# A change to a kernel

A Trainium2 kernel in raw Bass. Each change is traced through the code before it is run; then its result is given, and at the end why.

## The inputs

From the reference program:

~~~python
kernel_name = 'mk_xattn_ffn_d2_seqx_r4_265fa9'
~~~

The reference program's inputs, by name, type and shape:

~~~text
x: float32 [2, 1024, 256]
ctx_1024: float32 [2, 77, 256]
itok_BxS_0_511: int32 [2, 1024]
L0_xattn_Wq: float32 [256, 256]
L0_xattn_bq: float32 [256]
L0_xattn_Wk: float32 [256, 256]
L0_xattn_bk: float32 [256]
L0_xattn_Wv: float32 [256, 256]
L0_xattn_bv: float32 [256]
L0_xattn_Wo: float32 [256, 256]
L0_xattn_bo: float32 [256]
L0_ffn_gate_w: float32 [256, 8]
L0_ffn_gate_b: float32 [8]
L0_ffn_w1: float32 [8, 256, 256]
L0_ffn_b1: float32 [8, 256]
L0_ffn_w2: float32 [8, 256, 256]
L0_ffn_b2: float32 [8, 256]
L0_ffn_w3: float32 [8, 256, 256]
L0_ffn_b3: float32 [8, 256]
L1_xattn_w_kv_comp: float32 [256, 64]
L1_xattn_w_q_down: float32 [256, 96]
L1_xattn_w_q_up: float32 [96, 1024]
L1_xattn_w_q_rope: float32 [96, 1024]
L1_xattn_w_k_up: float32 [64, 1024]
L1_xattn_w_k_rope: float32 [64, 64]
L1_xattn_w_v_up: float32 [64, 1024]
L1_xattn_w_out: float32 [1024, 256]
L1_ffn_Wg: float32 [256, 8]
L1_ffn_We: float32 [8, 256, 256]
L1_ffn_be: float32 [8, 256]
~~~

## The kernel

This version passes the check below. Parts that the changes do not touch are left out, as marked.

~~~python
import numpy as np
import concourse.bass as bass
from concourse import mybir
from contextlib import ExitStack
P = 128
B = 2
S = 1024
D = 256
DK = D // P
TPB = S // P
NT = B * TPB
LK = 77
H = 16
HC = H // 2
UK = HC * LK
NJ = -(-UK // P)
HD = D // H
E = 8
# ... lines 19 to 21 left out
NL = 3
TOP = 2
NCH = (TOP * B * S + E * (P - 1)) // P
NSTR = 3
NIT = NCH // NSTR
STEPS = NL * NSTR
RING = 4
DQ = 96
# ... lines 30 to 35 stand in the diff
VW1 = HD + 1
def rows(j):
    return min(P, UK - P * j)
# ... lines 39 to 41 left out
def v_unit(q):
    return q // (2 * NJ), q // NJ % 2, q % NJ
def bcast(ap, axis, n):
    u = ap.unsqueeze(axis)
    shape = list(u.shape)
    shape[axis] = n
    return u.broadcast_to(shape)
def build(nc, io):
# ... lines 50 to 55 left out
    with ExitStack() as st:
        def sb(name, shape, dt=F32):
            return st.enter_context(nc.sbuf_tensor(name, shape, dt))
        def sem(name):
            return st.enter_context(nc.semaphore(name))
        ps = st.enter_context(nc.psum_tensor("ps", [P, 8, 512], F32))
# ... lines 62 to 65 left out
        xs = sb("xs", [P, 2, D])
        mv = sb("mv", [P, B, TPB, 2])
        rstd = sb("rstd", [P, B, TPB])
        epsv = sb("epsv", [P, B, TPB])
        power = sb("power", [P, B, TPB])
# ... lines 71 to 82 stand in the diff
        early = ExitStack()
# ... lines 84 to 90 stand in the diff
        knT = vw[:].rearrange("p b c j d -> p (b c j d)")[:, 0:NP2 * B * LK].rearrange("p (q b k) -> p q b k", q=NP2, b=B)
        room = b0[:].rearrange("p e l d -> p (e l d)")
        at = [0]
# ... lines 94 to 96 left out
        wkup = carve(H * RD)[0:DC]
        wvup = carve(H * RD)[0:DC]
        wqupT = carve(NP2 * DQ).rearrange("p (q c) -> p q c", q=NP2)
        wout = carve(NP2 * D).rearrange("p (q d) -> p q d", q=NP2)
        wkvc = carve(DK * DC).rearrange("p (k c) -> p k c", k=DK)
        wkr = carve(2 * 2 * RD).rearrange("p (v r) -> p v r", v=2)[0:DC]
# ... lines 103 to 108 stand in the diff
        wq = sb("wq", [P, DK, D])
        wk = sb("wk", [P, DK, D])
        wv = sb("wv", [P, DK, D])
# ... lines 112 to 117 left out
        vmask = sb("vmask", [P, NJ, HC])
# ... lines 119 to 122 left out
        vbd = sb("vbd", [P, B, 2, NJ, HC, VW1])
        vtmp = sb("vtmp", [P, 2, 4, P])
        qT = sb("qT", [P, 2, 2, P])
        pr = sb("pr", [P, 2, HC, LK])
        prT = sb("prT", [P, 2, NJ, P])
        flat_prT = prT[:].rearrange("p c j q -> p (c j q)")
        VTMP = [vtmp[:, 0], vtmp[:, 1]] + [t.rearrange("p (q d) -> p q d", q=4) for t in (
            pr[:, 1].rearrange("p h k -> p (h k)")[:, 0:4 * P], flat_prT[:, 0:4 * P], flat_prT[:, 4 * P:8 * P])]
# ... lines 131 to 137 stand in the diff
        gmax = sb("gmax", [E, B])
        gsum = sb("gsum", [E, B])
# ... lines 140 to 145 left out
        prob2 = sb("prob2", [P, NT, E])
        cmp16 = sb("cmp16", [P, E, NT])
        nch = sb("nch", [P, E])
# ... lines 149 to 155 stand in the diff
        rowhot = sb("rowhot", [P, 2, 8, P])
        chhot = sb("chhot", [P, TOP * NT, NCH])
        payload = sb("payload", [P, TOP * NT, 2, NCH])
        xng = payload[:].rearrange("p t v c -> p (t v c)")[:, 0:RING * D].rearrange("p (r d) -> p r d", r=RING)
# ... lines 160 to 171 left out
        work0 = sb("work0", [P, NP2 * PAD])
        vbdT = work0[:].rearrange("p (q c) -> p q c", q=NP2)
        w_ = lambda q: work0[:, NSTR * D * q:NSTR * D * (q + 1)].rearrange("p (s d) -> p s d", s=NSTR)
        g0 = w_(0)
        hT = w_(1).rearrange("p s (k q) -> p s k q", k=DK)
# ... lines 177 to 192 stand in the diff
        WCOLS = NW // NT
        we = sb("we", [P, NW])
        we_hi = sb("we_hi", [P, NW], F32R)
# ... lines 196 to 202 stand in the diff
        psm = sb("psm", [P, 2, HC])
        wg = sb("wg", [P, DK, E])
# ... lines 205 to 228 left out
        OT = ps[:, 6, D:2 * D].rearrange("p (c q) -> p c q", c=2)
# ... lines 230 to 238 left out
        sA = {n: sem("a_" + n) for n in (
            "stats aggr rstd ones_ready kv_ps kv_sb kbd_ready vbd_ready ctxT_ps ctxT_sb rep_ready xn_ready xT_ps xT_sb q_ps "
            "q_ready s_ps max_done sub_done exp_done pta_ps ptb_ps pta_ev ptb_ev o_ps rsum_done on_ready oT_ps oT_sb out_ps "
            "x1_ready aggr2 stats2 xo_ready x1_kept stats_kept").split()}
        sB = {n: sem("b_" + n) for n in (
            "const rstd xn_ready xT_ps xT_sb lg_ps lg_sb chain gexp pT_ps ind_ps ind_sb rank_ps payload rowhot rowhot_used "
            "tok_ready route_ready tp_ps tp_sb l_ps l_sb y_ready v_ps vT_sb v_tp v_sb o_ps x2_ready stats aggr").split()}
# ... lines 246 to 252 stand in the diff
            "we_in we_hi we_lo hi lo scaled summed acc w_in aggr rstd xn_ready xT_ps xT_sb lg_ps chain diff exp gT_ps gT_sb "
            "be_ps e_ps chain2 y_ready").split()}
        written = [sem(f"d_written{u}") for u in range(2)]
        c_w = sem("c_w")
        def vw_parts(t, b):
            return t[:, b, :, 0:NJ - 1], t[0:rows(NJ - 1), b, :, NJ - 1]
        VBANK = (2, 3, 7)
        block = st.enter_context(nc.Block())
        def wait(eng, s, n):
            if not isinstance(n, int) or n > 0:
                eng.wait_ge(s, n)
# ... lines 264 to 278 left out
        def _(sp):
            sp.dma_start(ctx[:], io["ctx_1024"].rearrange("b k d -> k b d")).then_inc(c_in, 16)
            sp.dma_start(ident[:], io["c_ident"]).then_inc(c_in, 16)
            sp.dma_start(wk[:], io["L0_xattn_Wk"].rearrange("(k p) n -> p k n", p=P)).then_inc(k_in, 16)
            sp.dma_start(bk[:], io["L0_xattn_bk"]).then_inc(k_in, 16)
            sp.dma_start(kmask[:], io["c_kmask"]).then_inc(k_in, 16)
            sp.dma_start(wv[:], io["L0_xattn_Wv"].rearrange("(k p) n -> p k n", p=P)).then_inc(v_in, 16)
            sp.dma_start(bv[:], io["L0_xattn_bv"].partition_broadcast(P)).then_inc(v_in, 16)
            sp.dma_start(vmask[:], io["c_vmask"]).then_inc(v_in, 16)
            sp.dma_start(wq[:], io["L0_xattn_Wq"].rearrange("(k p) n -> p k n", p=P)).then_inc(q_in, 16)
            sp.dma_start(bq[:], io["L0_xattn_bq"]).then_inc(q_in, 16)
            sp.dma_start(wo[:], io["L0_xattn_Wo"].rearrange("(k p) n -> p k n", p=P)).then_inc(q_in, 16)
            sp.dma_start(bo[:], io["L0_xattn_bo"].partition_broadcast(P)).then_inc(q_in, 16)
            sp.dma_start(gw[:], io["L0_ffn_gate_w"].rearrange("(k p) e -> p k e", p=P)).then_inc(g_in, 16)
            sp.dma_start(gb[:], io["L0_ffn_gate_b"]).then_inc(g_in, 16)
            for l, n in enumerate(("L0_ffn_w1", "L0_ffn_w2", "L0_ffn_w3")):
                for k in range(DK):
                    sp.dma_start(w0[:, :, l, k, :], io[n][:, P * k:P * k + P, :].rearrange("e p o -> p e o")).then_inc(w0_in, 16)
            for dst, n in ((wkup, "L1_xattn_w_k_up"), (wvup, "L1_xattn_w_v_up"), (wqupT, "L1_xattn_w_q_up"), (trig[:], "c_trig"),
                           (seg_i[:], "itok_BxS_0_511"), (krt, "c_ktrig"), (iok[:], "c_iok")):
                sp.dma_start(dst, io[n]).then_inc(c_w, 16)
            sp.dma_start(wout, io["L1_xattn_w_out"].rearrange("(q p) n -> p q n", p=P)).then_inc(c_w, 16)
# ... lines 301 to 309 stand in the diff
                sp.dma_start(wkr[:, 1, RD * a + half:RD * a + RD], io["L1_xattn_w_k_rope"][:, 0:half]).then_inc(c_w, 16)
            sp.wait_ge(sA["x1_ready"], NT)
            for dst, n in ((tri, "c_tri"), (ones, "c_ones"), (iot, "c_iota"), (rev8, "c_rev8"), (tri8, "c_tri8"), (tokid, "c_tokid")):
                sp.dma_start(dst[:], io[n]).then_inc(sB["const"], 16)
            for n in range(NT):
                b, j = tile_at(0, n)
# ... lines 316 to 322 stand in the diff
            for k in range(DK):
                sp.dma_start(by_k(we)[:, k, :].rearrange("p (e d) -> p e d", e=E), io["L1_ffn_We"][:, P * k:P * k + P, :].rearrange("e p d -> p e d")).then_inc(sD["we_in"], 16)
            sp.wait_ge(sB["x2_ready"], NT // 2)
            sp.dma_start(wg[:], io["L1_ffn_Wg"].rearrange("(k p) e -> p k e", p=P)).then_inc(sD["w_in"], 16)
            sp.dma_start(be[:], io["L1_ffn_be"]).then_inc(sD["w_in"], 16)
            sp.dma_start(iot8[:], io["c_iota"][:, 0:E]).then_inc(sD["w_in"], 16)
            for n in range(NT):
                b, j = tile_at(0, n)
                sp.wait_ge(sD["y_ready"], n + 1)
                sp.dma_start(io["out"][b, P * j:P * j + P, :], y[:, b, :]).then_inc(written[b], 16)
            for b in range(B):
                sp.wait_ge(written[b], 16 * TPB)
        @block.gpsimd
        def _(pool):
# ... lines 337 to 340 left out
            nc.gpsimd.tensor_tensor(rstd[:], mv[:, :, :, 1], epsv[:], ALU.add).then_inc(sA["rstd"], 1)
# ... lines 342 to 353 left out
            def body(i, u):
                if live(i, u):
                    b, j = tile_at(i, u)
                    jj = bass.ds(j, 1)
                    wait(pool, sA["xn_ready"], 2 * i + u + 1)
                    nc.gpsimd.tensor_tensor(x[:, b, jj, :].squeeze(1), x[:, b, jj, :].squeeze(1), bo[:], ALU.add).then_inc(sA["xo_ready"], 1)
            pipeline(pool, body)
            pool.wait_ge(sA["stats_kept"], NT)
            nc.gpsimd.memset(work0[:], 0.0).then_inc(sC["zero"], 1)
            pool.wait_ge(sA["aggr2"], NT)
# ... lines 364 to 375 stand in the diff
            pool.wait_ge(sC["vw_ps"], 2 * NJ)
            for c in range(NCH):
                it, s = c // NSTR, c % NSTR
                if it:
                    pool.wait_ge(sB["tp_ps"], NL * NSTR * (it - 1) + s + 1)
                pool.indirect_dma_start(out=g0[:, s, :], out_offset=None, in_=io["xn_dram"],
                                        in_offset=bass.IndirectOffsetOnAxis(ap=tok_i[:, c:c + 1], axis=0)).then_inc(gathered[s], 16)
            def rstd_of(done, s):
                pool.wait_ge(done, NT)
# ... lines 385 to 394 stand in the diff
            pool.wait_ge(sB["aggr"], NT // 2)
            nc.gpsimd.tensor_tensor(rstd[:], mv[:, :, :, 1], epsv[:], ALU.add).then_inc(sC["rstd"], 1)
            pool.wait_ge(sC["rstd"], 1)
            nc.gpsimd.tensor_tensor(rstd[:], rstd[:], power[:], ALU.pow).then_inc(sC["rstd"], 1)
            def body(i, u):
                n = 2 * i + u
                def norm(m, c):
                    wait(pool, sC["rsum_done"], 2 * m + c + 1)
                    nc.gpsimd.tensor_tensor(pc[:, c], pc[:, c], bcast(psm[:, c], 2, LK), ALU.mult).then_inc(sC["norm_done"], 1)
                def sub(m, c):
                    wait(pool, sC["max_done"], 2 * m + c + 1)
                    nc.gpsimd.tensor_tensor(pc[:, c], pc[:, c], bcast(pmax[:, c], 2, LK), ALU.subtract).then_inc(sC["sub_done"], 1)
# ... lines 407 to 412 left out
                if live(i, u):
                    wait(pool, sD["we_hi"], n + 1)
                    cols = bass.ds(2 * WCOLS * i + WCOLS * u, WCOLS)
                    nc.gpsimd.tensor_tensor(we_lo[:, cols], we[:, cols], we_hi[:, cols], ALU.subtract).then_inc(sD["we_lo"], 1)
            pipeline(pool, body)
            rstd_of(sD["aggr"], sD["rstd"])
            def split_tile(i, s):
                m = 2 * i + s
                wait(pool, sD["hi"], m + 1)
                wait(pool, sD["e_ps"], 4 * m - 4)
                nc.gpsimd.tensor_tensor(xlo[:, s % 2], xnT[:, s % 2], xhi[:, s % 2], ALU.subtract).then_inc(sD["lo"], 1)
            def body(i, u):
# ... lines 425 to 427 left out
                if live(i, u):
                    wait(pool, sD["scaled"], n + 1)
                    wait(pool, sD["y_ready"], n - 1)
                    nc.gpsimd.tensor_tensor(part[:, u, 0], part[:, u, 0], part[:, u, 1], ALU.add).then_inc(sD["summed"], 1)
# ... lines 432 to 434 left out
        def _(act):
            for g in range(2):
                for b in range(B):
                    act.dma_start(x[:, b, 4 * g:4 * g + 4, :], io["x"][b, 512 * g:512 * g + 512, :].rearrange("(j p) d -> p j d", p=P)).then_inc(x_in[g], 16)
# ... lines 439 to 444 left out
            def evac_xT(i, s):
# ... lines 446 to 448 left out
                nc.scalar.activation(xnT[:, s % 2], XT, ACT.Copy).then_inc(sA["xT_sb"], 1)
# ... lines 450 to 458 left out
            def body(i, u):
# ... lines 460 to 462 left out
                def weights(c):
                    wait(act, sA["pta_ps"], 2 * n + c + 1)
                    wait(act, sA["o_ps"], n)
                    nc.scalar.activation(prT[:, c, 0:3, :], PTA, ACT.Copy).then_inc(sA["pta_ev"], 1)
                    wait(act, sA["ptb_ps"], 2 * n + c + 1)
                    nc.scalar.activation(prT[:, c, 3, :], PTB[:, 0], ACT.Copy)
                    nc.scalar.activation(prT[0:rows(4), c, 4, :], PTB[0:rows(4), 1], ACT.Copy).then_inc(sA["ptb_ev"], 1)
# ... lines 470 to 472 left out
                if live(i, u):
                    weights(0)
# ... lines 475 to 481 stand in the diff
                    exponentials(0)
                if live(i, u):
# ... lines 484 to 489 left out
            def copies(ps_sem, k, dst, src, sb_sem, scale=1.0):
                act.wait_ge(ps_sem, k)
                nc.scalar.activation(dst, src, ACT.Copy, scale=scale).then_inc(sb_sem, 1)
            copies(sC["kvc_ps"], 1, kvcT, ps[0:DC, 7, 0:B * LK], sC["kvc_sb"])
# ... lines 494 to 496 left out
            def body(i):
                for r in range(RING):
# ... lines 499 to 501 left out
                    nc.scalar.activation(xnT[:, r % 2], ps[:, r, 0:D].rearrange("p (k q) -> p k q", k=DK), ACT.Copy).then_inc(sB["xT_sb"], 1)
# ... lines 503 to 505 left out
            for g in range(6):
                if g == 3:
                    act.wait_ge(sB["chain"], 3)
                    for b in range(B):
                        nc.scalar.activation(lg[:, b], lg[:, b], ACT.Exp, bias=gmax[:, b:b + 1], accum_out=gsum[:, b:b + 1]).then_inc(sB["gexp"], 1)
# ... lines 511 to 515 left out
            for b in range(B):
                if b:
                    act.wait_ge(sC["vw_ps"], NJ)
                act.wait_ge(sC["v_ps"], 3)
# ... lines 520 to 523 left out
                last.then_inc(sC["v_sb"], 1)
                for m in range(NJ):
                    act.wait_ge(sC["vw_ps"], NJ * b + m + 1)
# ... lines 527 to 534 left out
            def evac(it, k):
                l, s = k // NSTR, k % NSTR
                act.wait_ge(sB["tp_ps"], STEPS * it + k + 1)
                nc.scalar.activation(hT[:, s], ps[:, s, 0:D].rearrange("p (k q) -> p k q", k=DK),
                                     ACT.Relu if l else ACT.Copy).then_inc(sB["tp_sb"], 1)
            def outputs(it, s):
                act.wait_ge(sB["l_sb"], STEPS * it + STEPS - NSTR + s + 1)
                wait(act, sB["v_ps"], NSTR * (it - 1) + s + 1)
# ... lines 543 to 552 left out
                chunks(it)
            for s in range(1, NSTR):
                outputs(NIT - 1, s)
# ... lines 556 to 566 stand in the diff
                last.then_inc(sC["const_hi"], 1)
            def evac_xT(i, s):
                m = 2 * i + s
                wait(act, sC["xT_ps"], m + 1)
                nc.scalar.activation(xnT[:, s % 2], ps[:, 6, 0:D].rearrange("p (k q) -> p k q", k=DK), ACT.Copy).then_inc(sC["xT_sb"], 1)
            def evac_qc(i, s):
                m = 2 * i + s
# ... lines 574 to 579 stand in the diff
                n = 2 * i + u
                def weights(c):
                    wait(act, sC["pta_ps"], 2 * n + c + 1)
                    wait(act, sC["out_ps"], n)
                    nc.scalar.activation(pcT_hi[:, c, 0:3, :], PTA, ACT.Copy).then_inc(sC["pta_ev"], 1)
                    wait(act, sC["ptb_ps"], 2 * n + c + 1)
                    nc.scalar.activation(pcT_hi[:, c, 3, :], PTB[:, 0], ACT.Copy)
                    nc.scalar.activation(pcT_hi[0:rows(4), c, 4, :], PTB[0:rows(4), 1], ACT.Copy).then_inc(sC["ptb_ev"], 1)
# ... lines 588 to 602 left out
                if live(i, u):
                    cols = bass.ds(2 * WCOLS * i + WCOLS * u, WCOLS)
                    nc.scalar.activation(we_hi[:, cols], we[:, cols], ACT.Copy).then_inc(sD["we_hi"], 1)
            pipeline(act, body)
            def evac_xT(i, s):
# ... lines 608 to 610 left out
                wait(act, sD["lo"], m - 1)
                nc.scalar.activation(xnT[:, s % 2], ps[:, 4, 0:D].rearrange("p (k q) -> p k q", k=DK), ACT.Copy).then_inc(sD["xT_sb"], 1)
                wait(act, sD["xT_sb"], m + 1)
                wait(act, sD["e_ps"], 4 * m - 4)
                nc.scalar.activation(xhi[:, s % 2], xnT[:, s % 2], ACT.Copy).then_inc(sD["hi"], 1)
            evac_xT(0, 0)
            def body(i, u):
# ... lines 618 to 630 left out
                if live(i, u + 1):
                    wait(act, sD["gT_ps"], n + 2)
                    wait(act, sD["be_ps"], n)
                    nc.scalar.activation(gatesT[:, 1 - u, :], ps[0:E, 6, 0:P], ACT.Copy).then_inc(sD["gT_sb"], 1)
            pipeline(act, body)
        @block.vector
        def _(dve):
# ... lines 638 to 643 left out
            def normalise(i, s):
# ... lines 645 to 648 left out
                nc.vector.tensor_scalar(xn[:, b], x[:, b, jj, :], mv[:, b, jj, 0:1], rstd[:, b, jj],
                                        ALU.subtract, ALU.mult).then_inc(sA["xn_ready"], 1)
            def keep_stats(i, s):
                b, j = tile_at(i, s)
                nc.vector.tensor_copy(st_all[:, b, bass.ds(j, 1), :].squeeze(1), stats[:, b]).then_inc(sA["stats_kept"], 1)
# ... lines 654 to 691 left out
            def body(i, u):
# ... lines 693 to 696 left out
                def subtract(c):
                    wait(dve, sA["max_done"], 2 * n + 3 + c)
                    wait(dve, sA["ptb_ps"], 2 * n + 1 + c)
                    nc.vector.tensor_tensor(pr[:, c].rearrange("p (a h) k -> p a h k", a=2), S_(c),
                                            bcast(nmax[:, c].rearrange("p (a h) -> p a h", a=2), 3, LK),
                                            ALU.subtract).then_inc(sA["sub_done"], 1)
                if live(i, u - 1):
# ... lines 704 to 708 left out
                    nc.vector.tensor_tensor(on[:], O_[:, :, :, 0:HD], bcast(rsum[:], 3, HD), ALU.mult).then_inc(sA["on_ready"], 1)
# ... lines 710 to 717 left out
                if live(i, u - 1):
# ... lines 719 to 723 left out
                    nc.vector.tensor_tensor(xs[:, b], x[:, b, jj, :].squeeze(1), OUT, ALU.add).then_inc(sA["x1_ready"], 1)
                if live(i, u + 1):
                    subtract(1)
                if live(i, u - 1):
                    wait(dve, sA["x1_ready"], n)
                    wait(dve, sA["stats_kept"], n - 2)
                    nc.vector.bn_stats(stats[:, b], xs[:, b]).then_inc(sA["stats2"], 1)
                    nc.vector.tensor_copy(x[:, b, jj, :].squeeze(1), xs[:, b]).then_inc(sA["x1_kept"], 1)
# ... lines 732 to 738 left out
            links = [0]
            def then(ins):
# ... lines 741 to 747 stand in the diff
            then(nc.vector.tensor_scalar(seg[:, 1], seg[:, 0], 2.0, None, ALU.subtract))
            def normalise2(i, r):
                n = RING * i + r
                u, j = r % 2, (RING // 2) * i + r // 2
                jj = bass.ds(j, 1)
                wait(dve, sB["xT_ps"], n - RING + 1)
                wait(dve, stored[r], 16 * i)
                nc.vector.tensor_scalar(xng[:, r], x[:, u, jj, :], mv[:, u, jj, 0:1], rstd[:, u, jj],
                                        ALU.subtract, ALU.mult).then_inc(sB["xn_ready"], 1)
            def logits(i, r):
# ... lines 758 to 760 left out
                nc.vector.tensor_scalar(lg[:, u, bass.ds(P * j, P)], ps[0:E, 4 + u, 0:P], gb[:, 0:1], None, ALU.add).then_inc(sB["lg_sb"], 1)
# ... lines 762 to 782 left out
            src = prob
            for k in range(TOP):
# ... lines 785 to 789 left out
                if k == 0:
                    then(nc.vector.scalar_tensor_tensor(prob2[:], oneh[:, 0], -2.0, prob[:], ALU.mult, ALU.add))
                    src = prob2
            nc.vector.tensor_tensor(sel[:], oneh[:, 0], oneh[:, 1], ALU.add).then_inc(sB["route_ready"], 1)
# ... lines 794 to 819 left out
            for k in range(TOP):
                nc.vector.tensor_tensor(pay[:, k, :, 0, :], hot[:, k], bcast(tokid[:], 2, NCH), ALU.mult)
                nc.vector.tensor_tensor(pay[:, k, :, 1, :], hot[:, k], bcast(top[:, k], 2, NCH), ALU.mult).then_inc(sB["payload"], 1)
            for g in range(4):
# ... lines 824 to 826 left out
                nc.vector.tensor_tensor(rowhot[:, g % 2], bcast(rc[:, 0, a], 2, P), bcast(iot[:], 1, 8), ALU.is_equal).then_inc(sB["rowhot"], 1)
# ... lines 828 to 835 left out
            nc.vector.tensor_tensor(wexp[:], cmp8[:], bcast(wslot[:], 2, E), ALU.mult).then_inc(sB["route_ready"], 1)
# ... lines 837 to 839 left out
            def add_bias(it, k, e):
# ... lines 841 to 844 left out
                nc.vector.tensor_tensor(h0[:, s], ps[:, s, D:2 * D], b0[:, bass.ds(e, 1), l, :].squeeze(1), ALU.add).then_inc(sB["l_sb"], 1)
# ... lines 846 to 854 left out
            dve.wait_ge(sB["v_ps"], NCH)
            nc.vector.tensor_copy(vT[:], ps[:, 3:5, 0:E]).then_inc(sB["vT_sb"], 1)
            for m in range(NT // 2):
                b, j = 2 * m // TPB, 2 * m % TPB
                dve.wait_ge(sB["o_ps"], m + 1)
                nc.vector.tensor_tensor(x[:, b, j:j + 2, :], x[:, b, j:j + 2, :], ps[:, m % 4, :].rearrange("p (t d) -> p t d", t=2), ALU.add).then_inc(sB["x2_ready"], 1)
# ... lines 861 to 868 left out
            def normalise3(i, s):
                n = 2 * i + s
                b, j = tile_at(i, s)
                jj = bass.ds(j, 1)
                wait(dve, sC["xT_ps"], n - 1)
                nc.vector.tensor_scalar(xn[:, b], x[:, b, jj, :], mv[:, b, jj, 0:1], rstd[:, b, jj],
# ... lines 875 to 883 stand in the diff
            dve.wait_ge(sC["rstd"], 2)
            normalise3(0, 0)
            latents_lo(0, 0)
            def body(i, u):
                n = 2 * i + u
                def rotate(g):
# ... lines 890 to 897 stand in the diff
                    wait(dve, sC["s_ps"], m)
                    wait(dve, sC["ptb_ps"], m - 2)
                    nc.vector.tensor_tensor(pc[:, c].rearrange("p (a h) k -> p a h k", a=2), S_(c),
                                            negm[:, bass.ds(TPB * b + j, 1), :].unsqueeze(1).broadcast_to([P, 2, 4, LK]),
                                            ALU.add).then_inc(sC["mask_done"], 1)
                    wait(dve, sC["mask_done"], m)
                    nc.vector.tensor_reduce(pmax[:, c], pc[:, c], AX.X, ALU.max).then_inc(sC["max_done"], 1)
                def total(m, c):
# ... lines 906 to 908 left out
                    nc.vector.tensor_reduce(psm[:, c], pc[:, c], AX.X, ALU.add).then_inc(sC["sum_done"], 1)
                    wait(dve, sC["sum_done"], k)
                    nc.vector.reciprocal(psm[:, c], psm[:, c]).then_inc(sC["rsum_done"], 1)
                def weights_lo(c):
# ... lines 913 to 918 left out
                    nc.vector.tensor_tensor(pcT_lo[0:r, c, 4, :], PTB[0:r, 1], pcT_hi[0:r, c, 4, :], ALU.subtract).then_inc(sC["lo_done"], 1)
# ... lines 920 to 940 left out
                if live(i, u - 1):
# ... lines 942 to 945 left out
                    nc.vector.bn_stats(stats[:, bb], xs[:, bb]).then_inc(sC["stats"], 1)
                    nc.vector.tensor_copy(x[:, bb, jb, :].squeeze(1), xs[:, bb]).then_inc(sC["x_kept"], 1)
                if live(i, u):
# ... lines 949 to 953 left out
                    nc.vector.tensor_tensor(xs[:, b], x[:, b, jj, :].squeeze(1), ps[:, 7, 0:D], ALU.add).then_inc(sC["x_ready"], 1)
# ... lines 955 to 963 left out
            def normalise4(i, s):
# ... lines 965 to 968 left out
                nc.vector.tensor_scalar(xn[:, b], x[:, b, jj, :], mv[:, b, jj, 0:1], rstd[:, b, jj],
                                        ALU.subtract, ALU.mult).then_inc(sD["xn_ready"], 1)
# ... lines 971 to 973 left out
            def body(i, u):
# ... lines 975 to 982 left out
                def weigh(e):
                    if live(i, u):
# ... lines 985 to 987 left out
                        nc.vector.scalar_tensor_tensor(acc[:, u], ps[:, e // 2, D * (e % 2):D * (e % 2) + D], gates[:, u, e:e + 1], acc[:, u],
                                                       ALU.mult, ALU.add).then_inc(sD["acc"], 1)
# ... lines 990 to 1047 left out
        def _(pe):
# ... lines 1049 to 1071 left out
            def transpose_tile(i, s):
                m = 2 * i + s
                wait(pe, sA["xn_ready"], m + 1)
                wait(pe, sA["oT_sb"], m - 2)
# ... lines 1076 to 1089 left out
            def body(i, u):
# ... lines 1091 to 1129 left out
                if live(i, u - 1):
                    wait(pe, sA["oT_sb"], n)
                    for c in range(2):
                        last = nc.tensor.matmul(OUT, oT[:, c, :], wo[:, c, :], start=c == 0, stop=c == 1)
# ... lines 1134 to 1141 left out
                if live(i, u):
                    wait(pe, sA["x1_ready"], n)
                    apply_weights(0)
# ... lines 1145 to 1151 stand in the diff
            pe.wait_ge(sC["kvc_sb"], 1)
            for q in range(NP2):
                last = nc.tensor.matmul(ps[:, q // 3, (q % 3) * B * LK:(q % 3 + 1) * B * LK], wkup[:, P * q:P * q + P], kvcT, start=True, stop=True)
                if q % 3 == 2 or q == NP2 - 1:
                    last.then_inc(sC["kn_ps"], 1)
            for v in range(2):
                last = nc.tensor.matmul(ps[:, 3, v * B * LK:(v + 1) * B * LK], wkr[:, v, :], kvcT, start=True, stop=True)
            last.then_inc(sC["kr_ps"], 1)
            pe.wait_ge(g_in, 32)
            pe.wait_ge(sC["kn_sb"], 3)
            pe.wait_ge(sC["kr_sb"], 1)
# ... lines 1163 to 1190 left out
            for g in range(6):
                if g >= 2:
                    pe.wait_ge(sC["a_sb"], g - 1)
# ... lines 1194 to 1197 left out
                last.then_inc(sC["a_ps"], 1)
# ... lines 1199 to 1203 left out
            for q in range(NP2):
                last = nc.tensor.matmul(ps[:, VBANK[q // 3], (q % 3) * B * LK:(q % 3 + 1) * B * LK], wvup[:, P * q:P * q + P], kvcT, start=True, stop=True)
                if q % 3 == 2 or q == NP2 - 1:
                    last.then_inc(sC["v_ps"], 1)
# ... lines 1208 to 1215 left out
            def output_values(b):
                pe.wait_ge(sC["v_sb"], b + 1)
                for m in range(NJ):
                    if b == 0 and m < 2:
                        pe.wait_ge(sC["a_sb"], 6)
                    wait(pe, sC["vw_sb"], NJ * b + m - 1)
# ... lines 1222 to 1228 left out
                    last.then_inc(sC["vw_ps"], 1)
            def route(g):
                pe.wait_ge(sB["payload"], 2)
# ... lines 1232 to 1241 left out
            pe.wait_ge(sC["vw_sb"], 2 * NJ)
# ... lines 1243 to 1248 left out
            def values(it, s):
# ... lines 1250 to 1255 left out
                last.then_inc(sB["v_ps"], 1)
            def expert_of(it, s):
                return nc.tensor.value_load(ce_i[0:1, bass.ds(NSTR * it + s, 1)], min_val=0, max_val=E - 1)
            def transpose_step(it, k):
# ... lines 1260 to 1265 left out
                src = g0 if k < NSTR else h0
# ... lines 1267 to 1298 left out
            pe.wait_ge(sB["v_sb"], 1)
# ... lines 1300 to 1306 left out
            def transpose_tile(i, s):
                m = 2 * i + s
                wait(pe, sC["xn_ready"], m + 1)
                wait(pe, sC["rot_ready"], 4 * m)
                for k in range(DK):
                    last = nc.tensor.transpose(ps[:, 6, P * k:P * k + P], xn[:, s % 2, P * k:P * k + P], ident[:])
                last.then_inc(sC["xT_ps"], 1)
            def latents(i, s):
                wait(pe, sC["xT_sb"], 2 * i + s + 1)
                for k in range(DK):
                    last = nc.tensor.matmul(ps[0:DQ, 6, D:D + P], wqd[:, k, :], xnT[:, s % 2, k, :], start=k == 0, stop=k == DK - 1)
# ... lines 1318 to 1324 stand in the diff
                def transpose_weights(c):
                    flat = pc[:, c].rearrange("p h k -> p (h k)")
                    wait(pe, sC["norm_done"], 2 * n + c + 1)
                    wait(pe, sC["lo_done"], 2 * n + c)
# ... lines 1329 to 1333 left out
                def apply_weights(c):
                    wait(pe, sC["lo_done"], 2 * n + c + 1)
                    for j in range(NJ):
                        r = slice(0, rows(j))
                        for t, (a, w) in enumerate(((pcT_hi, vw_hi), (pcT_hi, vw_lo), (pcT_lo, vw_hi))):
                            last = nc.tensor.matmul(ps[:, 7, 0:D], a[r, c, j, :], w[r, u, c, j, :],
                                                    start=c == 0 and j == 0 and t == 0, stop=c == 1 and j == NJ - 1 and t == 2)
# ... lines 1341 to 1349 stand in the diff
                    for t, (q, w) in enumerate(((qc_hi, an_hi), (qc_hi, an_lo), (qc_lo, an_hi))):
                        nc.tensor.matmul(ps[:, g, 0:4 * LK], q[:, v, :], w[:, v, 4 * g:4 * g + 4, :].rearrange("p h k -> p (h k)"),
# ... lines 1352 to 1360 stand in the diff
                    wait(pe, sC["qlo"], n + 2)
                    project(0)
# ... lines 1363 to 1379 left out
                    transpose_tile(i, u + 2)
                if live(i, u + 1):
# ... lines 1382 to 1388 stand in the diff
                if live(i, u + 2):
                    latents(i, u + 2)
                if live(i, u):
# ... lines 1392 to 1395 left out
            pe.wait_ge(sC["lo_done"], 2 * NT)
# ... lines 1397 to 1407 left out
            def body(i, u):
                n = 2 * i + u
                v = 1 - u
                def experts(g):
# ... lines 1412 to 1415 left out
                    if g == 0:
                        wait(pe, sD["lo"], n + 1)
# ... lines 1418 to 1448 left out
def constants():
    import numpy as np
    f = np.float32
    row = np.arange(P)
    c = {"c_ident": np.eye(P, dtype=f)}
    c["c_tri"] = (row[:, None] < row[None]).astype(f)
    c["c_ones"] = np.ones((P, P), f)
    c["c_iota"] = np.tile(row.astype(f), (P, 1))
    c["c_rev8"] = np.tile(np.arange(E, 0, -1).astype(f), (P, 1))
    c["c_tri8"] = np.tile(np.tril(np.ones((E, E), f)), (P, 1, 1))
    c["c_tokid"] = (np.arange(NT)[None] * P + row[:, None]).astype(f)
    half = RD // 2
# ... lines 1461 to 1467 stand in the diff
    c["c_kmask"] = (row[:, None] // HD == np.arange(HC)[None]).astype(f)
    i = np.arange(NJ)[None, :] * P + row[:, None]
    c["c_vmask"] = ((i // LK)[:, :, None] == np.arange(HC)).astype(f)
    return c
def kernel(**inputs):
    import numpy as np
# ... lines 1474 to 1477 left out
    arrays, io = {}, {}
# ... lines 1479 to 1485 left out
    for name, a in data.items():
        arrays[f"in_{name}"] = a
        io[name] = nc.dram_tensor(f"in_{name}", a.shape, mb.dt.from_np(a.dtype), kind="ExternalInput").ap()
    io["out"] = nc.dram_tensor("out_0", (B, S, D), mb.dt.float32, kind="ExternalOutput").ap()
    io["xn_dram"] = nc.dram_tensor("xn_dram", (B * S, D), mb.dt.float32).ap()
# ... lines 1491 to 1493 left out
~~~

## The check

Each version is built for the chip and then run in the instruction-level simulator with its race detector on. The run must end, and the outputs must be finite and agree with the reference within bounds. A version can fail by a data race, a semaphore race, a deadlock, NaN or inf, wrong values, a read of memory that it has not written, or a refusal by the build. The simulator fills memory that was never written with NaN and refuses most reads of bytes that still belong to an earlier tile.

## Change 1, to the kernel above

~~~diff
--- before.py
+++ after.py
@@ -30,6 +30,7 @@
 DC = 64
 RD = 64
 NP2 = H // 2
+CW = 17
 SCALE = float(np.float32(1.0) / np.float32(np.sqrt(np.float32(2 * RD))))
 FMIN = float(np.finfo(np.float32).min)
 PAD = P + 2 * LK + P
@@ -71,12 +72,12 @@
         xn = sb("xn", [P, 2, D])
         xnT = sb("xnT", [P, 2, DK, P])
         wqd = sb("wqd", [P, DK, DQ])
-        trig = sb("trig", [P, S])
+        trig = sb("trig", [P, 2, S])
         negm = sb("negm", [P, NT, LK])
         seg_i = sb("seg_i", [P, NT], I32)
         seg = sb("seg", [P, 2, NT])
         iok = sb("iok", [P, LK])
-        kr2 = sb("kr2", [P, B, LK])
+        krbd = sb("krbd", [P, 2, B, 2, LK])
         gw = sb("gw", [P, DK, E])
         gb = sb("gb", [E, 1])
         ctxT = sb("ctxT", [P, DK, B, LK])
@@ -84,7 +85,7 @@
         def sb(name, shape, dt=F32):
             return early.enter_context(nc.sbuf_tensor(name, shape, dt))
         b0 = sb("b0", [P, E, NL, D])
-        wr2 = sb("wr2", [DQ, H, 2 * RD])
+        wr = sb("wr", [DQ, NP2, P])
         anope = sb("anope", [DQ, B, H, LK])
         vw = sb("vw", [P, B, 2, NJ, D])
         w0 = sb("w0", [P, E, NL, DK, D])
@@ -103,6 +104,7 @@
         kvcT = carve(B * LK)[0:DC]
         krt = carve(2 * LK).rearrange("p (v k) -> p v k", v=2)
         kruv = carve(2 * B * LK).rearrange("p (v b k) -> p v b k", v=2, b=B)
+        krp = [t[:].rearrange("p t d -> p (t d)")[:, 0:2 * B * LK].rearrange("p (v b k) -> p v b k", v=2, b=B) for t in (xn, xs)]
         phase = ExitStack()
         def sb(name, shape, dt=F32):
             return phase.enter_context(nc.sbuf_tensor(name, shape, dt))
@@ -131,7 +133,7 @@
         nmax = sb("nmax", [P, 2, HC])
         rsum = sb("rsum", [P, 2, HC])
         on = sb("on", [P, 2, HC, HD])
-        oT = sb("oT", [P, 2, P])
+        oT = vtmp[:, 0, 0:2]
         phase.close()
         phase = ExitStack()
         lg = sb("lg", [E, B, S])
@@ -149,7 +151,7 @@
         tri8 = sb("tri8", [P, E, E])
         cend = sb("cend", [P, E])
         base = sb("base", [P, E])
-        pos = sb("pos", [P, NT, E])
+        pos = prob2
         slot = sb("slot", [P, TOP * NT])
         slot_i = sb("slot_i", [P, 3, TOP * NT], I32)
         rc = sb("rc", [P, 2, TOP * NT])
@@ -177,16 +179,16 @@
         h0 = w_(2)
         y0 = w_(3)
         vT = sb("vT", [P, DK, E])
-        v0 = sb("v0", [E, D])
+        v0 = lg[:, 0, 0:D]
         phase.close()
         early.close()
         phase = ExitStack()
-        wr_hi = sb("wr_hi", [DQ, H, 2 * RD], F32R)
         an_hi = sb("an_hi", [DQ, B, H, LK], F32R)
         pcT_lo = sb("pcT_lo", [P, 2, NJ, P], F32R)
+        qc = sb("qc", [DQ, 2, P])
         qc_hi = sb("qc_hi", [DQ, 2, P], F32R)
-        sb("rest_of_b0", [P, E * NL * D - H * 2 * RD - B * H * LK - 2 * NJ * P - 2 * P])
-        wr_lo = sb("wr_lo", [DQ, H, 2 * RD], F32R)
+        sb("rest_of_b0", [P, E * NL * D - B * H * LK - 2 * NJ * P - 4 * P])
+        sb("place_of_wr", [DQ, NP2, P])
         an_lo = sb("an_lo", [DQ, B, H, LK], F32R)
         vw_lo = sb("vw_lo", [P, B, 2, NJ, D], F32R)
         NW = DK * E * D
@@ -196,7 +198,7 @@
         we_lo = sb("we_lo", [P, NW], F32R)
         vw_hi = sb("vw_hi", [P, B, 2, NJ, D], F32R)
         qc_lo = sb("qc_lo", [DQ, 2, P], F32R)
-        rot = sb("rot", [P, 4, 4, P])
+        rot = sb("rot", [P, 4, 2, 2, P])
         pc = sb("pc", [P, 2, HC, LK])
         pcT_hi = sb("pcT_hi", [P, 2, NJ, P], F32R)
         pmax = sb("pmax", [P, 2, HC])
@@ -246,7 +248,7 @@
         stored = [sem(f"b_stored{r}") for r in range(RING)]
         gathered = [sem(f"b_gathered{s}") for s in range(NSTR)]
         sC = {n: sem("c_" + n) for n in (
-            "const_hi const_lo vw_lo1 lo_done qlo kvc_ps kvc_sb kn_ps kn_sb v_ps v_sb a_ps a_sb kr_ps kr_sb kr_mul vw_ps "
+            "qc_whole const_hi const_lo vw_lo1 lo_done qlo kvc_ps kvc_sb kn_ps kn_sb v_ps v_sb a_ps a_sb kr_ps kr_sb kr_mul vw_ps "
             "vw_sb zero rstd xn_ready xT_ps xT_sb qc_ps qc_sb rope_ps rot_ready s_ps mask_done max_done sub_done exp_done "
             "sum_done rsum_done norm_done pta_ps ptb_ps pta_ev ptb_ev out_ps x_ready x_kept stats stats_kept").split()}
         sD = {n: sem("d_" + n) for n in (
@@ -301,9 +303,7 @@
             sp.dma_start(wkvc, io["L1_xattn_w_kv_comp"].rearrange("(k p) n -> p k n", p=P)).then_inc(c_w, 16)
             sp.dma_start(wqd[:], io["L1_xattn_w_q_down"].rearrange("(k p) n -> p k n", p=P)).then_inc(c_w, 16)
             half = RD // 2
-            wqr = io["L1_xattn_w_q_rope"].rearrange("c (h r) -> c h r", h=H)
-            for dst, src in ((wr2[:, :, 0:RD], wqr), (wr2[:, :, RD:RD + half], wqr[:, :, half:RD]), (wr2[:, :, RD + half:], wqr[:, :, 0:half])):
-                sp.dma_start(dst, src).then_inc(c_w, 16)
+            sp.dma_start(wr[:].rearrange("c q r -> c (q r)"), io["L1_xattn_w_q_rope"]).then_inc(c_w, 16)
             for a in range(2):
                 sp.dma_start(wkr[:, 0, RD * a:RD * a + RD], io["L1_xattn_w_k_rope"]).then_inc(c_w, 16)
                 sp.dma_start(wkr[:, 1, RD * a:RD * a + half], io["L1_xattn_w_k_rope"][:, half:RD]).then_inc(c_w, 16)
@@ -316,7 +316,7 @@
                 sp.wait_ge(sB["xn_ready"], n + 1)
                 sp.dma_start(io["xn_dram"][P * (TPB * b + j):P * (TPB * b + j + 1), :], xng[:, n % RING, :]).then_inc(stored[n % RING], 16)
             sp.wait_ge(sC["vw_ps"], 2 * NJ)
-            sp.wait_ge(sC["kr_mul"], 3)
+            sp.wait_ge(sC["kr_mul"], 9)
             for l, n in enumerate(("L0_ffn_b1", "L0_ffn_b2", "L0_ffn_b3")):
                 sp.dma_start(b0[:, :, l, :], io[n].partition_broadcast(P)).then_inc(w0_in, 16)
             sp.wait_ge(sB["l_sb"], NL * NCH)
@@ -364,12 +364,17 @@
             nc.gpsimd.tensor_tensor(rstd[:], mv[:, :, :, 1], epsv[:], ALU.add).then_inc(sB["rstd"], 1)
             pool.wait_ge(sB["rstd"], 1)
             nc.gpsimd.tensor_tensor(rstd[:], rstd[:], power[:], ALU.pow).then_inc(sB["rstd"], 1)
+            nc.gpsimd.memset(krbd[:], 0.0).then_inc(sC["kr_mul"], 1)
             pool.wait_ge(sC["kr_sb"], 1)
-            for v in range(2):
-                last = nc.gpsimd.tensor_tensor(kruv[:, v], kruv[:, v], bcast(krt[:, v], 1, B), ALU.mult)
-                last.then_inc(sC["kr_mul"], 1)
-            pool.wait_ge(sC["kr_mul"], 2)
-            nc.gpsimd.tensor_tensor(kr2[:], kruv[:, 0], kruv[:, 1], ALU.add).then_inc(sC["kr_mul"], 1)
+            for w in range(2):
+                for v in range(2):
+                    nc.gpsimd.tensor_tensor(krp[w][:, v], kruv[:, v if w == 0 else 1 - v], bcast(krt[:, v], 1, B), ALU.mult).then_inc(sC["kr_mul"], 1)
+            pool.wait_ge(sC["kr_mul"], 5)
+            for w, op in enumerate((ALU.add, ALU.subtract)):
+                for a in range(2):
+                    r = slice(RD * a, RD * a + RD)
+                    nc.gpsimd.tensor_tensor(krbd[r, w, :, a, :], krp[w][r, 0], krp[w][r, 1], op).then_inc(sC["kr_mul"], 1)
+                    pool.wait_ge(sC["kr_mul"], 6 + 2 * w + a)
             for r in range(RING):
                 pool.wait_ge(stored[r], 16 * NT // RING)
             pool.wait_ge(sB["tok_ready"], 1)
@@ -385,10 +390,9 @@
                 nc.gpsimd.tensor_tensor(rstd[:], mv[:, :, :, 1], epsv[:], ALU.add).then_inc(s, 1)
                 pool.wait_ge(s, 1)
                 nc.gpsimd.tensor_tensor(rstd[:], rstd[:], power[:], ALU.pow).then_inc(s, 1)
-            for k, (lo, whole, hi) in enumerate(((wr_lo[:], wr2[:], wr_hi[:]), (an_lo[:], anope[:], an_hi[:]))):
-                pool.wait_ge(sC["const_hi"], k + 1)
-                nc.gpsimd.tensor_tensor(lo, whole, hi, ALU.subtract).then_inc(sC["const_lo"], 1)
-            pool.wait_ge(sC["const_hi"], 3)
+            pool.wait_ge(sC["const_hi"], 1)
+            nc.gpsimd.tensor_tensor(an_lo[:], anope[:], an_hi[:], ALU.subtract).then_inc(sC["const_lo"], 1)
+            pool.wait_ge(sC["const_hi"], 2)
             for lo, whole, hi in zip(vw_parts(vw_lo, 0), vw_parts(vw, 0), vw_parts(vw_hi, 0)):
                 last = nc.gpsimd.tensor_tensor(lo, whole, hi, ALU.subtract)
             last.then_inc(sC["const_lo"], 1)
@@ -475,7 +479,7 @@
                 if live(i, u - 1):
                     wait(act, sA["oT_ps"], n)
                     wait(act, sA["out_ps"], n - 1)
-                    nc.scalar.activation(oT[:], OT, ACT.Copy).then_inc(sA["oT_sb"], 1)
+                    nc.scalar.activation(oT, OT, ACT.Copy).then_inc(sA["oT_sb"], 1)
                 if live(i, u + 2):
                     evac_xT(i, u + 2)
                 if live(i, u + 1):
@@ -556,11 +560,10 @@
             act.wait_ge(sB["v_tp"], 1)
             nc.scalar.activation(v0[:], ps[0:E, 5, 0:D], ACT.Copy).then_inc(sB["v_sb"], 1)
             act.wait_ge(sB["l_sb"], NL * NCH)
-            act.wait_ge(c_w, 19 * 16)
+            act.wait_ge(c_w, CW * 16)
             act.wait_ge(sC["a_sb"], 6)
             act.wait_ge(sC["vw_sb"], 2 * NJ)
-            for hi, whole in ((wr_hi[:], wr2[:]), (an_hi[:], anope[:])):
-                nc.scalar.activation(hi, whole, ACT.Copy).then_inc(sC["const_hi"], 1)
+            nc.scalar.activation(an_hi[:], anope[:], ACT.Copy).then_inc(sC["const_hi"], 1)
             for b in range(B):
                 for hi, whole in zip(vw_parts(vw_hi, b), vw_parts(vw, b)):
                     last = nc.scalar.activation(hi, whole, ACT.Copy)
@@ -574,6 +577,7 @@
                 wait(act, sC["qc_ps"], m + 1)
                 wait(act, sC["s_ps"], 2 * m - 2)
                 nc.scalar.activation(qc_hi[:, s % 2, :], ps[0:DQ, 6, D:D + P], ACT.Copy).then_inc(sC["qc_sb"], 1)
+                nc.scalar.activation(qc[:, s % 2, :], ps[0:DQ, 6, D:D + P], ACT.Copy).then_inc(sC["qc_whole"], 1)
             evac_xT(0, 0)
             evac_qc(0, 0)
             def body(i, u):
@@ -741,7 +745,7 @@
                 links[0] += 1
                 ins.then_inc(sB["chain"], 1)
                 dve.wait_ge(sB["chain"], links[0])
-            dve.wait_ge(c_w, 19 * 16)
+            dve.wait_ge(c_w, CW * 16)
             tmp = chhot[:].rearrange("p t c -> p (t c)")[:, 0:NT * LK].rearrange("p (t k) -> p t k", t=NT)
             then(nc.vector.tensor_copy(seg[:, 0], seg_i[:]))
             nc.vector.tensor_tensor(negm[:], bcast(iok[:], 1, NT), bcast(seg[:, 0], 2, LK), ALU.is_gt)
@@ -875,9 +879,9 @@
                                         ALU.subtract, ALU.mult).then_inc(sC["xn_ready"], 1)
             def latents_lo(i, s):
                 m = 2 * i + s
-                wait(dve, sC["qc_sb"], m + 1)
+                wait(dve, sC["qc_whole"], m + 1)
                 nc.vector.tensor_tensor(qc_lo[:, s % 2, :], ps[0:DQ, 6, D:D + P], qc_hi[:, s % 2, :], ALU.subtract).then_inc(sC["qlo"], 1)
-            dve.wait_ge(sC["const_hi"], 4)
+            dve.wait_ge(sC["const_hi"], 3)
             for lo, whole, hi in zip(vw_parts(vw_lo, 1), vw_parts(vw, 1), vw_parts(vw_hi, 1)):
                 last = nc.vector.tensor_tensor(lo, whole, hi, ALU.subtract)
             last.then_inc(sC["vw_lo1"], 1)
@@ -890,8 +894,8 @@
                     b, j = tile_at(i, u + 1)
                     wait(dve, sC["rope_ps"], 4 * (n + 1) + g + 1)
                     wait(dve, sC["s_ps"], 2 * n + 1 + g // 2)
-                    nc.vector.tensor_tensor(rot[:, g], ps[:, 6, :].rearrange("p (h q) -> p h q", h=4),
-                                            bcast(trig[:, bass.ds(P * j, P)], 1, 4), ALU.mult).then_inc(sC["rot_ready"], 1)
+                    nc.vector.tensor_tensor(rot[:, g], bcast(ps[:, 6, 0:2 * P].rearrange("p (h q) -> p h q", h=2), 1, 2),
+                                            bcast(trig[:, :, bass.ds(P * j, P)], 2, 2), ALU.mult).then_inc(sC["rot_ready"], 1)
                 def mask(c):
                     b, j = tile_at(i, u + 1)
                     m = 2 * (n + 1) + c + 1
@@ -1145,7 +1149,7 @@
                     apply_weights(1).then_inc(sA["o_ps"], 1)
             pipeline(pe, body)
             pe.wait_ge(sA["x1_ready"], NT)
-            pe.wait_ge(c_w, 19 * 16)
+            pe.wait_ge(c_w, CW * 16)
             for k in range(DK):
                 last = nc.tensor.matmul(ps[0:DC, 7, 0:B * LK], wkvc[:, k, :], ctxT[:, k], start=k == 0, stop=k == DK - 1)
             last.then_inc(sC["kvc_ps"], 1)
@@ -1318,7 +1322,7 @@
                 last.then_inc(sC["qc_ps"], 1)
             transpose_tile(0, 0)
             latents(0, 0)
-            pe.wait_ge(sC["const_lo"], 2)
+            pe.wait_ge(sC["const_lo"], 1)
             def body(i, u):
                 n = 2 * i + u
                 v = 1 - u
@@ -1341,9 +1345,8 @@
                     return last
                 def project(g):
                     wait(pe, sC["rot_ready"], 4 * (n + 1) + g)
-                    for h in range(4 * g, 4 * g + 4):
-                        for t, (w, q) in enumerate(((wr_hi, qc_hi), (wr_hi, qc_lo), (wr_lo, qc_hi))):
-                            last = nc.tensor.matmul(ps[:, 6, P * (h % 4):P * (h % 4) + P], w[:, h, :], q[:, v, :], start=t == 0, stop=t == 2)
+                    for q in range(2):
+                        last = nc.tensor.matmul(ps[:, 6, P * q:P * q + P], wr[:, 2 * g + q, :], qc[:, v, :], start=True, stop=True)
                     last.then_inc(sC["rope_ps"], 1)
                 def nope(g):
                     wait(pe, sC["mask_done"], 2 * n + 1 + g // 2)
@@ -1352,9 +1355,11 @@
                                          start=t == 0, stop=False, skip_group_check=True)
                 def rope(g):
                     wait(pe, sC["rot_ready"], 4 * (n + 1) + g + 1)
-                    for h in range(4):
-                        last = nc.tensor.matmul(ps[:, g, LK * h:LK * h + LK], rot[:, g, h, :], kr2[:, v, :],
-                                                start=False, stop=h == 3, skip_group_check=True)
+                    for q in range(2):
+                        for w in range(2):
+                            last = nc.tensor.matmul(ps[:, g, 2 * LK * q:2 * LK * (q + 1)], rot[:, g, w, q, :],
+                                                    krbd[:, w, v].rearrange("p a k -> p (a k)"),
+                                                    start=False, stop=q == 1 and w == 1, skip_group_check=True)
                     if g % 2:
                         last.then_inc(sC["s_ps"], 1)
                 if live(i, u + 1):
@@ -1382,7 +1387,7 @@
                     rope(3)
                 if live(i, u):
                     if isinstance(i, int) and n == 0:
-                        pe.wait_ge(sC["const_lo"], 3)
+                        pe.wait_ge(sC["const_lo"], 2)
                         pe.wait_ge(sC["vw_lo1"], 1)
                     wait(pe, sC["x_ready"], n)
                     apply_weights(0)
@@ -1461,7 +1466,7 @@
     inv = (f(1.0) / f(10000.0) ** (np.arange(half, dtype=f) / f(half))).astype(f)
     ang = np.arange(S, dtype=f)[None] * inv[:, None]
     cos, sin = np.cos(ang).astype(f), np.sin(ang).astype(f)
-    c["c_trig"] = np.concatenate([cos, cos, -sin, sin])
+    c["c_trig"] = np.stack([np.concatenate([cos] * 4), np.concatenate([sin, -sin] * 2)], 1)
     kc, ks = np.concatenate([cos, cos])[:, :LK], np.concatenate([-sin, sin])[:, :LK]
     c["c_ktrig"] = np.stack([np.concatenate([kc, kc]), np.concatenate([ks, ks])], 1)
     c["c_iok"] = np.tile(np.arange(LK, dtype=f), (P, 1))
~~~

### Trace

1. Hunks in order.
- Constant `CW = 17`.
- `trig` to `[P, 2, S]`; `kr2` becomes `krbd [P, 2, B, 2, LK]`.
- `wr2` becomes `wr [DQ, NP2, P]`, still between `b0` and `anope`.
- `krp`: views over `xn` and `xs`.
- `oT` becomes a view of `vtmp`; `pos` becomes `prob2`; `v0` a view of `lg`.
- Last phase: `wr_hi`, `wr_lo` gone, `qc` added in the old `b0` bytes, `place_of_wr` added.
- `rot` to `[P, 4, 2, 2, P]`; semaphore `qc_whole`.
- SP: one `wr` load; `kr_mul` wait 9.
- Pool: memset, four products, four sums; `const_lo` chain shortened.
- ACT: `oT`, `const_hi` shortened, `evac_qc` copies twice.
- DVE: `latents_lo` waits `qc_whole`, `const_hi` 3, new `rotate`.
- PE: waits on `const_lo`, new `project` and `rope` (banks 6 and 0 to 3).
- Host: new `c_trig`.

2. `c_w` count. The tuple loop has 7 loads, then `wout`, `wkvc`, `wqd` make 10. The `wkr` loop has 3 loads for each of 2 values of `a`, so 6. Before: 10+3+6 = 19, the old constant. After: 10+1+6 = 17, which is `CW`. All three waits (ACT, DVE, PE) use it. The `wr` load is `[96, 8*128]` from `c (h r)` of 16*64 = 1024 columns, so it matches.

3. Layout. `b0` holds 8*3*256 = 6144 words per partition. The new occupants are `an_hi` 2464, `pcT_lo` 1280, `qc` 256, `qc_hi` 256, and the filler 6144-2464-1280-512 = 1888; the sum is 6144. `place_of_wr` is 1024 words like `wr`, so `an_lo` still starts on `anope` and `vw_lo` on `vw`. Is `wr` destroyed before the late phase reads it? `room` carves `b0` only, `knT` sits in `vw`, and no printed line writes `place_of_wr`. `wr` keeps its SP data, and PE waits for it with `pe.wait_ge(c_w, CW * 16)`.
   `qc` lies in `b0` bytes: its first write follows ACT's `act.wait_ge(sB["l_sb"], NL * NCH)`, after the last bias read.
   Growth: `trig` +4096 bytes, `krbd` +1848, `wr` -4096, so +1848. Phase one returns 1024 (`oT`); phase two returns 512 and 1024. Growth is small, and the total cannot be formed.

4. `krbd` production. Pool memsets (`kr_mul` 1), then does four products (5), then `pool.wait_ge(sC["kr_mul"], 5)`, then four sums, each waited: 6, 7, 8, 9. SP's wait of 9 equals 1+4+4, so `krt` and `kruv` in `b0` are read before the bias loads overwrite them. The sums use partitions 0-63 and 64-127, and completion waits separate them from the products and from one another, as the Trainium skill (GPSIMD Engine Reference) asks where one Q7 core could read another's output. No operand is in PSUM.
   Size of `krp`: 2*2*77 = 308 of 512 words.

5. Are `xn` and `xs` idle when Pool writes them? Pool has passed `pool.wait_ge(sA["aggr2"], NT)`. `xs` is read by `bn_stats` and then by the `x1_kept` copy on the adjacent line. The aggregate of tile 15 needs its `bn_stats`; no aggregate stands between those two lines, so it follows the copy on DVE, whose queue is strict FIFO by the Trainium skill (TensorE page). `kr_sb` also comes after PE's `x1_ready` wait of 16, so `xn` transposes are over. The next visible `xn` write, `normalise3`, follows `dve.wait_ge(sC["rstd"], 2)`, which Pool raises after the sums. Routing lines between are left out; printed scratch there is `chhot`, not these buffers.

6. Does PE see `krbd`? PE waits `const_lo` 1 before the loop; Pool raises it after its own wait for `kr_mul` 9. Closed.

7. Arithmetic. Let q = [x1, x2] and rotated key k' = [k1 cos - k2 sin, k2 cos + k1 sin]. The wanted product is (x1 cos - x2 sin)k'1 + (x2 cos + x1 sin)k'2. With `c_trig`, w=0 gives x·cos against k'; w=1 gives [x1 sin, -x2 sin], so its key must be [k'2, k'1].
   `krp[0]` is k·cos and swap·[-sin, sin]; ADD gives k'. `krp[1]` is swap·cos = [k2 cos, k1 cos] and k·[-sin, sin] = [-k1 sin, k2 sin]; SUBTRACT gives [k2 cos + k1 sin, k1 cos - k2 sin] = [k'2, k'1]. Signs agree.
   Block a of `krbd` is nonzero only on partitions 64a to 64a+63, where `wr` puts head a of the pair; the rest is the memset zero.

8. Head indices. Group g uses pairs 2g and 2g+1, that is heads 4g to 4g+3. Rope column range 154q to 154q+153 holds heads 4g+2q and 4g+2q+1, matching `nope` columns 0:308. For g=3, q=1: pair 7, heads 14 and 15. `krbd[:, w, v]` selects b = v, as `kr2[:, v, :]` did.

9. `rotate` shapes. PSUM `[P,2,P]` broadcast at axis 1 is (w, q, col); `trig` `[P,2,P]` broadcast at axis 2 is (w, q, col). Three free dims fit the 3-D patterns that the Trainium skill names for this instruction, and only one input is in PSUM. `rot[:, g]` reuse: the wait `s_ps` 2n+1+g//2 covers `rope(g)` of the previous tile.

10. PSUM bits. `project` runs single matmuls with `start=True` in bank 6; the latents at 256:384 of that bank have already been consumed, since `wait(pe, sC["qlo"], n + 2)` precedes `project(0)`. In banks 0-3 `nope` starts the group and `rope` adds with `start=False` on the same columns and all 128 partitions. No new `start` falls between. Both operands of `project` are fp32, so are those of `rope`.

11. `qc`. First trip: `evac_qc(0,0)` copies `qc_hi`, then `qc` (`qc_whole` 1). `latents_lo(0,0)` waits 1 and raises `qlo` 1, and PE with n=-1 waits `qlo` 1. ACT's FIFO covers `qc_hi` under the later increment. Middle, m=5: ACT waits `s_ps` 8; tile 3's last rope brings it to 8, after all of tile 3's `project` reads of slot 1. Last, m=15: `s_ps` 28, tile 13 done. Could ACT's second read of bank 6 meet a DVE or PE access? DVE waits `qc_whole`, PE waits `qlo` behind it, so no collision.

12. `const_hi` and `const_lo`. `an` is 1, `vw` b=0 is 2, `vw` b=1 is 3; Pool waits 1 and 2, DVE waits 3. Pool raises `const_lo` 1 and 2; PE waits 1 and 2. All are reachable.

13. Aliases. `v0` `[8, 256]` is written after `v_tp`, long after the gate exponentials used `lg`. `prob2` is last needed in the k=1 choice, before `sel`; `pos` is written in left-out lines, which must follow the ranking of `sel`. `oT` is on `VTMP[0]`: is the value build finished? Its guard lines are left out. The same list lends `prT` and `pr[:, 1]`, which tile 0 overwrites before `oT` is first written (`oT_ps` needs tile 0's weights), so an order on that scratch already exists upstream. For `VTMP[0]` itself the order rests on unseen lines.

14. Weighing. No printed line gives a fault. The riskiest new access is the reuse of `xn` and `xs` as key scratch, closed by `pool.wait_ge(sA["aggr2"], NT)`; `oT` over `vtmp` and the exact space remain partly unseen. The forecast is a pass.

Verdict before the run: it passes the check (chance of passing: 85 in 100).

### Result

The version failed with a data race.

~~~text
RaceCondition: Single-core race (core 0)
WRITE(vw_hi) without proper synchronization with prior op WRITE(lg) which is Activation instruction #442, but this WRITE is only synchronized with Activation instructions through #441.
Prior Instruction I-1080 : ACT Activation wait:S[b_v_tp]>=1 out=[dt.float32@lg_set:[[2048, 8], [1, 256]]] in=[dt.float32@ps_set+2560:[[4096, 8], [1, 256]], 0, 1, 0] func=ActivationFunctionType.Copy  update:S[b_v_sb]++1
Current Instruction I-1086 : ACT Activation out=[dt.float32r@vw_hi_set:[[5120, 128], [1280, 2], [1, 1024]]] in=[dt.float32@vw_set:[[5120, 128], [1280, 2], [1, 1024]], 0, 1, 0] func=ActivationFunctionType.Copy 
~~~

## Why change 1 failed

Another version passed the same check. Against the failing version:

~~~diff
--- before.py
+++ after.py
@@ -179,7 +179,7 @@
         h0 = w_(2)
         y0 = w_(3)
         vT = sb("vT", [P, DK, E])
-        v0 = lg[:, 0, 0:D]
+        v0 = payload[:].rearrange("p t v c -> p (t v c)")[0:E, 0:D]
         phase.close()
         early.close()
         phase = ExitStack()
~~~

`v0 = lg[:, 0, 0:D]` puts the value tile into bytes that the next phase gives to `vw_hi`. `b0`, `wr`, `anope`, `vw` and `w0` take 6144+1024+2464+5120+12288 = 27040 words, and `lg` comes next. The late tensors before `vw_hi` take 6144+1024+2464+5120+3·4096 = 27040 words too, so `vw_hi` starts on `lg`.

ACT writes `v0` (I-1080, number 442), then `an_hi`, then `vw_hi` (I-1086). Its waits between (`l_sb`, `c_w`, `a_sb`, `vw_sb`) do not cover I-1080's completion, hence "only synchronized … through #441". The message decides that ACT's program order alone does not count.

The repair moves `v0` into `payload`, at least 5884 words past `lg`'s start by the printed sizes; `vw_hi` spans 5120. At that least offset the late tensor is `rot`, which DVE writes only after its `rstd` wait; tensors in left-out lines may move `payload` further on. That removes the overlap with `vw_hi`, a cure rather than a silenced check.

The Trainium skill gives ScalarE a strict FIFO, so the reported write pair alone may land in order. A chip would likely still be harmed (not run): PE waits `v_sb`, and ACT waits for no PE use of `v0` before overwriting it. The `v0` matmul itself is left out.

The trace in hindsight. Step 13 went wrong: "`v0` `[8, 256]` is written after `v_tp`, long after the gate exponentials used `lg`." It checked only the earlier users of `lg` and assumed nothing later took those bytes. `v0` is the last buffer named before `phase.close()` and `early.close()`, and ACT enters the next phase directly.

Step 3 had begun the address sum but stopped at `vw_lo` on `vw`. Adding `we`, `we_hi` and `we_lo` (4096 words each) equals `w0`'s 12288, which puts `vw_hi` exactly on `lg`. The ACT lines from `act.wait_ge(sB["v_tp"], 1)` to the `vw_hi` copies then show no wait on `v_sb` or `o_ps`.

Step 14's "No printed line gives a fault" is therefore false. The access it named riskiest, `xn` and `xs`, was not the one reported.

To carry over. When a buffer becomes a view of another tensor in a phase that closes, lay out the next phase's addresses over the new place, and check that its first writer there waits for the buffer's write and last read, even on the same engine.
